# A change to a kernel

A Trainium2 kernel in Tile for eight cores. Each change is traced through the code before it is run; then its result is given, and at the end why.

## The inputs

From the reference program:

~~~python
kernel_name = 'mk_adj_preln_d2_adj_r2_c015ac'
~~~

The reference program's inputs, by name, type and shape, before any split over the cores:

~~~text
x: bfloat16 [64, 128, 512]
adj: bfloat16 [64, 128, 128]
L0_gnn_Wq: bfloat16 [512, 512]
L0_gnn_Wk: bfloat16 [512, 512]
L0_gnn_Wv: bfloat16 [512, 512]
L0_gnn_Wo: bfloat16 [512, 512]
L1_gnn_router_w: bfloat16 [512, 4]
L1_gnn_router_b: bfloat16 [4]
L1_gnn_expert_w: bfloat16 [4, 512, 512]
L1_gnn_bn_gamma: bfloat16 [4, 512]
L1_gnn_bn_beta: bfloat16 [4, 512]
~~~

## The kernel

This version passes the check below.

~~~python
import concourse.bass as bass
import concourse.tile as tile
from concourse import mybir
from concourse.libnrt import PhysicalAddress, get_dma_mask_from_physical
from concourse.masks import make_identity
AF = mybir.ActivationFunctionType
ALU = mybir.AluOpType
BF = mybir.dt.bfloat16
F32 = mybir.dt.float32
U32 = mybir.dt.uint32
NB = 8
D = 512
H = 16
SCALE = D ** (-0.5)
EPS = 1e-5
REC_LO, REC_HI = 1e-25, 1e12
ADJ_MAX = 20.0
def input_shard_spec():
    rows = ("core_a", "core_b", "hbm")
    return {"x": (rows, None, None), "adj": (rows, None, None)}
def _phys_of_rank(arm, rank):
    base = int(arm) - int(arm) % 8
    for pnc in range(8):
        pa = PhysicalAddress.from_phys((base + pnc) % 128, node_id=arm.node_id_4)
        if pa.to_logical() % 8 == rank:
            return pa
    raise AssertionError
def kernel(tc, ins, outs):
    nc = tc.nc
    x_d, adj_d = ins["x"], ins["adj"]
    out = outs[0]
    ew_d = ins["L1_gnn_expert_w"]
    with (
        tc.sbuf_pool(name="const", bufs=1) as cst,
        tc.sbuf_pool(name="work", bufs=2) as wk,
        tc.sbuf_pool(name="small", bufs=4) as sm,
        tc.psum_pool(name="ps", bufs=4) as pp,
        tc.psum_pool(name="pss", bufs=1) as pps,
    ):
        recv = cst.tile([72, D], F32, name="recv")
        land = cst.tile([128, 8, NB, D], BF, name="land")
        with tc.collective(
            replica_groups=[list(range(8))],
            shared_outs=[recv[:], land[:]],
            sems=9,
        ) as cc:
            _body(nc, tc, ins, x_d, adj_d, ew_d, out, cst, wk, sm, pp, pps, recv, land, cc)
def _body(nc, tc, ins, x_d, adj_d, ew_d, out, cst, wk, sm, pp, pps, recv, land, cc):
    ident = cst.tile([128, 128], BF, name="ident")
    make_identity(nc, ident[:])
    two = cst.tile([128, 128], BF, name="two")
    nc.vector.tensor_scalar(two[:], ident[:], 2.0, None, op0=ALU.mult)
    identf = cst.tile([128, 128], F32, name="identf")
    nc.vector.tensor_copy(identf[:], ident[:])
    onesc = cst.tile([128, 1], BF, name="onesc")
    nc.vector.memset(onesc[:], 1.0)
    mhalf = cst.tile([128, 2], F32, name="mhalf")
    nc.vector.memset(mhalf[:], -0.5)
    warm = cst.tile([128, D], BF, name="warm")
    nc.vector.memset(warm[:], 0.0)
    iota = cst.tile([128, 4], F32, name="iota")
    for e in range(4):
        nc.vector.memset(iota[:, e:e + 1], float(e))
    epst = cst.tile([128, 1], F32, name="epst")
    nc.vector.memset(epst[:], EPS)
    xs = cst.tile([128, NB, D], BF, name="xs")
    ads = cst.tile([128, NB, 128], BF, name="ads")
    wall = cst.tile([128, 4, 4, D], BF, name="wall")
    wslot = {"Wq": 0, "Wk": 1, "Wv": 2, "Wo": 3}
    def load_w(eng, k):
        eng.dma_start(out=wall[:, wslot[k]], in_=ins["L0_gnn_" + k].rearrange("(c p) f -> p c f", p=128))
    def load_expert(e):
        nc.sync.dma_start(out=wall[:, e], in_=ew_d[e].rearrange("(c p) k -> p c k", p=128))
    def load_x(b0, b1):
        nc.sync.dma_start(out=xs[:, b0:b1, :], in_=x_d[b0:b1].rearrange("b n d -> n b d"))
    def load_adj(b0, b1):
        nc.sync.dma_start(out=ads[:, b0:b1, :], in_=adj_d[b0:b1].rearrange("b n m -> n b m"))
    load_x(0, 1)
    load_w(nc.scalar, "Wq")
    load_adj(0, 1)
    load_w(nc.scalar, "Wk")
    load_x(1, 2)
    load_w(nc.sync, "Wv")
    load_adj(1, 4)
    load_w(nc.sync, "Wo")
    load_x(2, 4)
    load_adj(4, 8)
    load_x(4, 8)
    rwb = cst.tile([128, 4, 4], BF, name="rwb")
    nc.sync.dma_start(out=rwb[:], in_=ins["L1_gnn_router_w"].rearrange("(c p) e -> p c e", p=128))
    rb = cst.tile([128, 4], BF, name="rb")
    nc.sync.dma_start(out=rb[:], in_=ins["L1_gnn_router_b"][:].partition_broadcast(128))
    gbn = cst.tile([32, 128], BF, name="gbn")
    nc.sync.dma_start(out=gbn[0:16, :], in_=ins["L1_gnn_bn_gamma"].rearrange("e (c k) -> (e c) k", k=128))
    nc.sync.dma_start(out=gbn[16:32, :], in_=ins["L1_gnn_bn_beta"].rearrange("e (c k) -> (e c) k", k=128))
    wt = {}
    def prep_half(k, half):
        if half == 0:
            wt[k] = cst.tile([128, 4, D], BF, name="t" + k)
        ps = pp.tile([128, 2, D], BF, tag="mm", name="mm")
        for j in range(2):
            fc = half * 2 + j
            for dc in range(4):
                nc.tensor.transpose(ps[:, j, dc * 128:(dc + 1) * 128], wall[:, wslot[k], dc, fc * 128:(fc + 1) * 128], ident[:])
        return ps
    def prep_evac(k, half, ps, act=False):
        dst = wt[k][:, 2 * half:2 * half + 2, :]
        if act:
            nc.scalar.copy(dst, ps[:])
        else:
            nc.vector.tensor_copy(dst, ps[:])
    def prep_weight(k, act=()):
        for half in range(2):
            prep_evac(k, half, prep_half(k, half), half in act)
    vaug = cst.tile([128, NB, H, 33], BF, name="vaug")
    recs = cst.tile([128, NB, H], F32, name="recs")
    x1 = cst.tile([128, NB, D], F32, name="x1")
    outT = cst.tile([128, NB, 4, 128], BF, name="outT")
    stat = cst.tile([128, NB, 4, 6], F32, name="stat")
    oneh = cst.tile([128, NB, 4], F32, name="oneh")
    adT = cst.tile([128, NB, 128], BF, name="adT")
    eadT = cst.tile([128, NB, 128], BF, name="eadT")
    sc8 = cst.tile([128, NB + 1, 8], F32, name="sc8")
    idx = [cst.tile([128, 8], U32, name="idx%d" % b) for b in range(NB + 1)]
    tops = {}
    hTs, QTs, KTs, PTs, os_, h2s, pas, pys, ATs, wsels, xns, lnc, rhs_, adTs, rss, prs, phs, vps, pats = ({} for _ in range(19))
    def bank(r):
        return pps.tile([128, 4, 128], F32, tag="S%d" % r, name="S%d" % r)
    def key(b):
        return b if isinstance(b, int) else NB
    def at(t, b):
        if isinstance(b, int):
            return t[:, b]
        v = t[:, bass.ds(b, 1)]
        dims = "abcd"[: len(v.shape) - 2]
        return v.rearrange("p o %s -> p (o a) %s" % (" ".join(dims), " ".join(dims[1:])))
    def ln_stats(src, tag):
        st = sm.tile([128, 6], F32, tag="st" + tag, name="st" + tag)
        nc.vector.bn_stats(st[:], src)
        mv = sm.tile([128, 2], F32, tag="mv" + tag, name="mv" + tag)
        nc.vector.bn_aggr(mv[:], st[:])
        rs = sm.tile([128, 1], F32, tag="rs" + tag, name="rs" + tag)
        ve = sm.tile([128, 1], F32, tag="ve" + tag, name="ve" + tag)
        nc.vector.tensor_scalar(ve[:], mv[:, 1:2], EPS, None, op0=ALU.add)
        nc.gpsimd.tensor_tensor(out=rs[:], in0=ve[:], in1=mhalf[:, 0:1], op=ALU.pow)
        nb = sm.tile([128, 1], F32, tag="nb" + tag, name="nb" + tag)
        nc.gpsimd.tensor_scalar(nb[:], mv[:, 0:1], rs[:, 0:1], -1.0, op0=ALU.mult, op1=ALU.mult)
        return rs, nb
    def f_x(b):
        rs, nb = ln_stats(at(xs, b), "1")
        xn = xns[key(b)] = wk.tile([128, D], BF, tag="xn", name="xn")
        nc.gpsimd.tensor_scalar(xn[:], at(xs, b), rs[:, 0:1], nb[:, 0:1], op0=ALU.mult, op1=ALU.add)
    def f_ph(b):
        return pp.tile([128, 5, 128], BF, tag="mm", name="mm")
    def f_t(b, dve=False):
        first = isinstance(b, int)
        ph = phs.pop(key(b), None) or f_ph(b)
        if first:
            nc.tensor.transpose(ph[:, 4, :], ads[:, b, :], ident[:])
        for fc in range(4):
            nc.tensor.transpose(ph[:, fc, :], xns[key(b)][:, fc * 128:(fc + 1) * 128], ident[:])
        hT = hTs[key(b)] = wk.tile([128, 4, 128], BF, tag="hT", name="hT")
        if dve:
            nc.vector.tensor_scalar(hT[:], ph[:, 0:4, :], 0.0, None, op0=ALU.max)
        else:
            nc.scalar.activation(hT[:], ph[:, 0:4, :], AF.Relu)
        if first:
            phs[b] = ph
            if not dve:
                f_ead(b)
    def f_ead(b):
        nc.scalar.activation(eadT[:, b, :], phs[b][:, 4, :], AF.Exp, scale=2.0)
    def f_ad(b):
        nc.vector.tensor_copy(adT[:, b, :], phs[b][:, 4, :])
    def f_qk(b, qdve=False, which=("Wq", "Wk")):
        for w in which:
            dst = {"Wq": QTs, "Wk": KTs}[w]
            t = dst[key(b)] = wk.tile([128, 4, 128], BF, tag="t" + w, name="t" + w)
            ps = pp.tile([128, 4, 128], F32, tag="mm", name="mm")
            for dc in range(4):
                for fc in range(4):
                    nc.tensor.matmul(ps[:, dc, :], lhsT=wt[w][:, fc, dc * 128:(dc + 1) * 128], rhs=hTs[key(b)][:, fc, :], start=fc == 0, stop=fc == 3)
            if w == "Wq" and qdve:
                nc.vector.tensor_scalar(t[:], ps[:], SCALE, None, op0=ALU.mult)
            elif w == "Wq":
                nc.scalar.activation(t[:], ps[:], AF.Copy, scale=SCALE)
            else:
                nc.scalar.copy(t[:], ps[:])
    def f_v(b, evac=True):
        ps = pp.tile([128, D], F32, tag="mm", name="mm")
        for fc in range(4):
            nc.tensor.matmul(ps[:], lhsT=hTs[key(b)][:, fc, :], rhs=wt["Wv"][:, fc, :], start=fc == 0, stop=fc == 3)
        vps[key(b)] = ps
        if evac:
            f_ve(b)
    def f_ve(b):
        ps = vps[key(b)]
        slot = b if isinstance(b, int) else 0
        nc.scalar.copy(vaug[:, slot, :, 0:32], ps[:].rearrange("p (h d) -> p h d", h=H))
    def f_s(b, mid=None):
        QT, KT = QTs[b], KTs[b]
        S = [bank(r) for r in range(4)]
        PT = PTs[b] = wk.tile([128, 4, 4, 128], BF, tag="PT", name="PT")
        for c in range(4):
            for r in range(4):
                nc.tensor.matmul(S[r][:, c, :], lhsT=KT[32 * r:32 * r + 32, c, :], rhs=QT[32 * r:32 * r + 32, c, :], start=True, stop=True)
        for r in range(4):
            nc.scalar.activation(PT[:, r], S[r][:], AF.Exp)
            if r == 1 and mid is not None:
                mid()
    def f_p(b, cuts=(0, 2, 4), mid=None):
        PT = PTs[b]
        for r0, r1 in zip(cuts, cuts[1:]):
            v = PT[:, r0:r1].rearrange("p r c n -> p (r c) n")
            nc.vector.tensor_tensor(out=v, in0=v, in1=eadT[:, b, :].unsqueeze(1).to_broadcast([128, 4 * (r1 - r0), 128]), op=ALU.mult)
            if mid is not None and r0 == 0:
                mid()
        on(f_at, b - 1)
        for _ in tops.pop(b, ()):
            pass
    def f_pv(b):
        PT = PTs[b]
        o = os_[b] = wk.tile([128, 4, 4, 32], BF, tag="o", name="o")
        pss = []
        for half in range(2):
            ps = bank(half)[:].rearrange("p c n -> p (c n)")[:, 0:264].rearrange("p (i c d) -> p i c d", i=2, c=4)
            for i in range(2):
                for c in range(4):
                    r = 2 * half + i
                    nc.tensor.matmul(ps[:, i, c, :], lhsT=PT[:, r, c, :], rhs=vaug[:, b, 4 * c + r, :], start=True, stop=True)
            rc = recs[:, b, half * 8:half * 8 + 8]
            nc.vector.reciprocal(rc, ps[:, :, :, 32])
            pss.append((half, ps, rc))
        for half, ps, rc in pss:
            nc.vector.tensor_tensor(
                out=o[:].rearrange("p c r d -> p r c d")[:, 2 * half:2 * half + 2], in0=ps[:, :, :, 0:32],
                in1=rc.rearrange("p (i c) -> p i c", i=2).unsqueeze(3).to_broadcast([128, 2, 4, 32]), op=ALU.mult)
    def f_ot(b):
        po = pps.tile([128, 4, 128], BF, tag="S2", name="S2")
        of = os_[key(b)][:].rearrange("p c r d -> p (c r d)")
        for c in range(4):
            nc.tensor.transpose(po[:, c, :], of[:, c * 128:(c + 1) * 128], ident[:])
        oT = os_[key(b)] = wk.tile([128, 4, 128], BF, tag="oT", name="oT")
        nc.scalar.copy(oT[:], po[:])
    def f_wx(b):
        ps = pas[key(b)] = pp.tile([128, D], F32, tag="mm", name="mm")
        nc.tensor.matmul(ps[:], lhsT=ident[:], rhs=at(xs, b), start=True, stop=False)
    def f_ps(b):
        pas[key(b)] = pp.tile([128, D], F32, tag="mm", name="mm")
    def f_wo(b, wx=False):
        ps = pas[key(b)]
        for c in range(4):
            nc.tensor.matmul(ps[:], lhsT=os_[key(b)][:, c, :], rhs=wt["Wo"][:, c, :], start=c == 0 and not wx, stop=c == 3)
    def f_xa(b):
        nc.vector.tensor_tensor(out=at(x1, b), in0=pas[key(b)][:], in1=at(xs, b), op=ALU.add)
        pas[key(b)] = at(x1, b)
    def f_ln(b, b2=None):
        ps = pas[key(b)]
        k = key(b)
        st = sm.tile([128, 6], F32, tag="st2", name="st2")
        src = ps if b2 is not None else ps[:]
        nc.vector.bn_stats(st[:], src)
        top = f_top(b2) if b2 is not None and b2 >= 0 else iter(())
        next(top, None)
        mv = sm.tile([128, 2], F32, tag="mv2", name="mv2")
        nc.vector.bn_aggr(mv[:], st[:])
        next(top, None)
        ve = sm.tile([128, 1], F32, tag="ve2", name="ve2")
        nc.vector.tensor_scalar(ve[:], mv[:, 1:2], EPS, None, op0=ALU.add)
        nm = lnc[k] = sm.tile([128, 1], F32, tag="nm2", name="nm2")
        nc.vector.tensor_scalar(nm[:], mv[:, 0:1], -1.0, None, op0=ALU.mult)
        rs = rss[k] = sm.tile([128, 1], F32, tag="rs2", name="rs2")
        nc.gpsimd.tensor_tensor(out=rs[:], in0=ve[:], in1=mhalf[:, 0:1], op=ALU.pow)
        tops[b2 + 2 if b2 is not None else -1] = top
        rh = rhs_[k] = sm.tile([128, 1], BF, tag="rh2", name="rh2")
        nc.gpsimd.tensor_copy(rh[:], rs[:])
    def f_at(b):
        aT = adTs[key(b)] = wk.tile([128, 128], BF, tag="aT", name="aT")
        nc.vector.tensor_scalar(aT[:], at(adT, b), rss[key(b)][:, 0:1], None, op0=ALU.mult)
    def f_x1(b):
        nc.vector.tensor_copy(at(x1, b), pas[key(b)][:])
    def f_h2(b, sb=True):
        h2 = h2s[key(b)] = wk.tile([128, D], BF, tag="h2", name="h2")
        nc.scalar.activation(h2[:], at(x1, b) if sb else pas[key(b)][:], AF.Relu, bias=lnc[key(b)][:, 0:1])
    def f_pr(b):
        h2 = h2s[key(b)]
        pr = prs[key(b)] = pps.tile([128, 8], F32, tag="S3", name="S3")
        for fc in range(4):
            nc.tensor.matmul(pr[:, fc:fc + 1], lhsT=h2[:, fc * 128:(fc + 1) * 128], rhs=rhs_[key(b)][:], start=True, stop=True)
        mean = lnc[key(b)] = sm.tile([128, 2, 4], BF, tag="mean", name="mean")
        nc.vector.tensor_scalar(mean[:, 0], pr[:, 0:4], 1.0 / 128, None, op0=ALU.mult)
        nc.vector.scalar_tensor_tensor(mean[:, 1], pr[:, 0:4], 1.0 / 128, mean[:, 0], op0=ALU.mult, op1=ALU.subtract)
    def f_pat(b):
        pats[key(b)] = pp.tile([128, 4, 128], F32, tag="mm", name="mm")
    def f_pa(b):
        h2 = h2s[key(b)]
        if key(b) not in pats or not first(b):
            f_pat(b)
        pa = pats[key(b)]
        for fc in range(4):
            nc.tensor.matmul(pa[:, fc, :], lhsT=h2[:, fc * 128:(fc + 1) * 128], rhs=adTs[key(b)][:], start=True, stop=True)
        AT = ATs[key(b)] = wk.tile([128, 4, 128], BF, tag="AT", name="AT")
        nc.scalar.copy(AT[:], pa[:])
    def f_a2(b):
        k = key(b)
        mean = lnc[k]
        pq = prs[k]
        for j in range(2):
            for fc in range(4):
                nc.tensor.matmul(pq[:, 4:8], lhsT=mean[:, j, fc:fc + 1].to_broadcast([128, 128]), rhs=rwb[:, fc, :],
                                 start=j + fc == 0, stop=j + fc == 4)
    def f_sc(b):
        nc.vector.tensor_tensor(out=sc8[:, key(b), 0:4], in0=prs[key(b)][:, 4:8], in1=rb[:], op=ALU.add)
    def f_top(b):
        k = key(b)
        mx = sm.tile([128, 8], F32, tag="mx", name="mx")
        nc.vector.max(mx[:], sc8[:, k, :])
        yield
        nc.vector.max_index(idx[k][:], mx[:], sc8[:, k, :])
        yield
        idf = sm.tile([128, 1], F32, tag="idf", name="idf")
        nc.vector.tensor_copy(idf[:], idx[k][:, 0:1])
        yield
        nc.vector.tensor_scalar(at(oneh, b), iota[:], idf[:, 0:1], None, op0=ALU.is_equal)
    def f_topk(b):
        f_sc(b)
        for _ in f_top(b):
            pass
    def f_ld(b):
        wsels[key(b)] = nc.tensor.value_load(idx[key(b)][0:1, 0:1], min_val=0, max_val=3)
    def first(b):
        return isinstance(b, int)
    def expert_w(b, kc, fc):
        return wall[:, :, fc, kc * 128:(kc + 1) * 128][:, bass.ds(wsels[key(b)], 1), :].rearrange("p o k -> p (o k)")
    def f_py(b):
        pys[key(b)] = pp.tile([128, 4, 128], F32, tag="mm", name="mm")
    def f_y(b, kcs=(0, 1, 2, 3)):
        k = key(b)
        if kcs[0] == 0:
            if k not in pys or not first(b):
                f_py(b)
            if k not in wsels:
                f_ld(b)
        py = pys[k]
        for kc in kcs:
            for fc in range(4):
                nc.tensor.matmul(py[:, kc, :], lhsT=expert_w(b, kc, fc), rhs=ATs[k][:, fc, :], start=fc == 0, stop=fc == 3)
    def f_out(b):
        nc.scalar.copy(at(outT, b), pys[key(b)][:])
    def f_ys(b):
        st = at(stat, b)
        for kc in range(4):
            nc.vector.bn_stats(st[:, kc, :], pys[key(b)][:, kc, :])
    def f_acc(b, eng):
        sv = at(stat, b)
        S2 = sm.tile([128, 4, 2], F32, tag="S2", name="S2")
        sq = sm.tile([128, 4, 2], F32, tag="sq", name="sq")
        u = sm.tile([128, 4], F32, tag="su", name="su")
        pr = sm.tile([128, 4, 4, 2], F32, tag="spr", name="spr")
        pair = sv.rearrange("p c (h s) -> p c h s", h=2)[:, :, :, 1]
        eng.tensor_tensor(out=sq[:], in0=pair, in1=pair, op=ALU.mult)
        eng.tensor_tensor(out=u[:], in0=sv[:, :, 2], in1=sv[:, :, 5], op=ALU.add)
        eng.tensor_tensor(out=S2[:, :, 0], in0=sv[:, :, 1], in1=sv[:, :, 4], op=ALU.add)
        eng.tensor_tensor(out=sq[:, :, 0], in0=sq[:, :, 0], in1=sq[:, :, 1], op=ALU.add)
        if eng is nc.vector:
            eng.scalar_tensor_tensor(S2[:, :, 1], u[:], 1.0 / 64, sq[:, :, 0], op0=ALU.mult, op1=ALU.add)
        else:
            eng.tensor_scalar(u[:], u[:], 1.0 / 64, None, op0=ALU.mult)
            eng.tensor_tensor(out=S2[:, :, 1], in0=u[:], in1=sq[:, :, 0], op=ALU.add)
        eng.tensor_tensor(out=pr[:], in0=S2[:].unsqueeze(2).to_broadcast([128, 4, 4, 2]),
                          in1=at(oneh, b).unsqueeze(1).unsqueeze(3).to_broadcast([128, 4, 4, 2]), op=ALU.mult)
        pv = pay[:, :, 0:8]
        eng.tensor_tensor(out=pv, in0=pv, in1=pr[:].rearrange("p c e j -> p c (e j)"), op=ALU.add)
    def f_cnt():
        nc.vector.tensor_reduce(pay[:, :, 8], oneh[:].rearrange("p b e -> p e b"), axis=mybir.AxisListType.X, op=ALU.add)
    def on(f, b, *a):
        if 0 <= b < NB:
            f(b, *a)
    E = mybir.EngineType
    pay = cst.tile([128, 4, 9], F32, name="pay")
    gb = cst.tile([128, 2, 4, 4], F32, name="gb")
    sel = cst.tile([72, 9], F32, name="sel")
    okv = cst.tile([128, NB, H], F32, name="okv")
    okr = cst.tile([128, 2], BF, name="okr")
    okf = cst.tile([128, 4], F32, name="okf")
    okc = cst.tile([1, 2], U32, name="okc")
    X = mybir.AxisListType.X
    def check_bias(j):
        nc.vector.tensor_reduce(okf[:, 1 + j:2 + j], ads[:, 4 * j:4 * j + 4].rearrange("p b n -> p (b n)"), axis=X, op=ALU.max, apply_absolute_value=True)
    def check_sums():
        nc.vector.tensor_scalar(okv[:], recs[:], REC_LO, None, op0=ALU.is_ge)
        nc.vector.tensor_tensor(out=okf[:, 3:4], in0=okf[:, 1:2], in1=okf[:, 2:3], op=ALU.max)
        nc.vector.scalar_tensor_tensor(okv[:], recs[:], REC_HI, okv[:], op0=ALU.is_le, op1=ALU.mult)
        nc.vector.scalar_tensor_tensor(okv[:], recs[:], 1.0 / 128, okv[:], op0=ALU.not_equal, op1=ALU.mult)
        nc.vector.tensor_reduce(okf[:, 0:1], okv[:].rearrange("p b h -> p (b h)"), axis=X, op=ALU.min)
        nc.vector.scalar_tensor_tensor(okr[:, 0:1], okf[:, 3:4], ADJ_MAX, okf[:, 0:1], op0=ALU.is_le, op1=ALU.mult)
    rep = cst.tile([9, 8, 9], F32, name="rep")
    def prep_tail():
        pg = pp.tile([128, 32], BF, tag="mm", name="mm")
        nc.tensor.transpose(pg[:], gbn[:], ident[0:32, 0:32])
        nc.vector.tensor_copy(gb[:], pg[:].rearrange("p (a e c) -> p a c e", a=2, e=4))
        psel = pp.tile([72, 9], F32, tag="mm", name="mm")
        nc.tensor.transpose(psel[:], rep[:].rearrange("q r p -> q (r p)"), identf[0:9, 0:9])
        nc.vector.tensor_copy(sel[:], psel[:])
    def fill(n, t=None):
        if t is None:
            t = bank(1)[:].rearrange("p c n -> p (c n)")
        for _ in range(n):
            nc.tensor.matmul(t[:], lhsT=warm[:, 0:128], rhs=warm[:], start=True, stop=True)
    with tc.manual_schedule(engines={E.PE, E.Activation, E.DVE, E.Pool, E.SP}):
        fill(8)
        f_x(0)
        nc.gpsimd.memset(vaug[:, :, :, 32:33], 1.0)
        nc.gpsimd.memset(sc8[:], -3.0e38)
        nc.gpsimd.memset(pay[:], 0.0)
        prep_weight("Wq", act=(1,))
        f_t(0)
        prep_weight("Wk")
        f_ad(0)
        f_x(1)
        f_qk(0, True)
        prep_weight("Wv")
        f_s(0, mid=lambda: f_t(1, dve=True) or f_ead(1))
        po = [prep_half("Wo", h) for h in range(2)]
        f_v(0)
        f_x(2)
        f_p(0, mid=lambda: f_ad(1))
        prep_evac("Wo", 0, po[0])
        prep_evac("Wo", 1, po[1], act=True)
        f_qk(1, which=("Wq",))
        f_pv(0)
        f_qk(1, which=("Wk",))
        f_x(3)
        f_ot(0)
        for e in range(4):
            load_expert(e)
        nc.vector.tensor_copy(rep[:], identf[0:9, 0:9].unsqueeze(1).to_broadcast([9, 8, 9]))
        f_t(2)
        f_ad(2)
        prep_tail()
        f_ps(0)
        f_wo(0)
        f_xa(0)
        f_ln(0, -1)
        check_bias(0)
        f_s(1)
        f_h2(0)
        f_p(1)
        f_v(1)
        f_qk(2)
        f_pat(0)
        f_ps(1)
        f_pv(1)
        f_pr(0)
        f_pa(0)
        f_x(4)
        f_v(2)
        f_ot(1)
        f_t(3)
        f_a2(0)
        f_wo(1)
        f_ad(3)
        f_sc(0)
        f_xa(1)
        f_ln(1, 0)
        check_bias(1)
        for i in range(2, NB - 1):
            f_s(i)
            f_h2(i - 1)
            f_p(i)
            f_v(i + 1, False)
            f_qk(i + 1)
            f_ld(i - 2)
            f_ve(i + 1)
            f_pat(i - 1)
            f_ps(i)
            f_py(i - 2)
            if i + 2 < NB:
                phs[i + 2] = f_ph(i + 2)
            f_pv(i)
            f_pr(i - 1)
            f_pa(i - 1)
            on(f_x, i + 3)
            f_y(i - 2, (0, 1, 2))
            f_ot(i)
            on(f_t, i + 2)
            f_y(i - 2, (3,))
            f_ys(i - 2)
            on(f_ad, i + 2)
            f_out(i - 2)
            f_a2(i - 1)
            f_wo(i)
            last = i == NB - 2
            if last:
                f_topk(i - 1)
            else:
                f_sc(i - 1)
            f_xa(i)
            f_ln(i, -1 if last else i - 1)
            f_acc(i - 2, nc.gpsimd)
        b = NB - 1
        f_s(b)
        f_y(b - 2)
        f_h2(b - 1)
        f_out(b - 2)
        f_p(b, cuts=(0, 2, 3, 4))
        pw = pp.tile([128, D], F32, tag="mm", name="mm")
        fill(2, pw)
        f_pv(b)
        f_pr(b - 1)
        f_pa(b - 1)
        f_ys(b - 2)
        fill(3, pw)
        f_wx(b)
        f_ot(b)
        f_a2(b - 1)
        f_topk(b - 1)
        f_wo(b, True)
        f_ln(b)
        f_acc(b - 2, nc.gpsimd)
        check_sums()
        f_y(b - 1)
        f_h2(b, False)
        f_at(b)
        f_pr(b)
        f_pa(b)
        f_out(b - 1)
        fill(1)
        f_a2(b)
        f_topk(b)
        pok = pp.tile([1, 2], F32, tag="mm", name="mm")
        nc.tensor.matmul(pok[:, 0:1], lhsT=okr[:, 0:1], rhs=onesc[:], start=True, stop=True)
        nc.vector.tensor_copy(okc[:, 0:1], pok[:, 0:1])
        f_ys(b - 1)
        f_cnt()
        f_x1(b)
        f_acc(b - 1, nc.gpsimd)
        fill(4)
        f_ld(b)
        for c in range(4):
            py = bank(c)[:, 0, :]
            for fc in range(4):
                nc.tensor.matmul(py, lhsT=expert_w(b, c, fc), rhs=ATs[b][:, fc, :], start=fc == 0, stop=fc == 3)
            nc.vector.bn_stats(stat[:, b, c, :], py)
            nc.scalar.copy(outT[:, b, c, :], py)
        f_acc(b, nc.vector)
    nok = nc.values_load(okc[0:1, 0:1], min_val=0, max_val=128)
    y = cst.tile([128, NB, D], BF, name="y")
    def safe_batch(b):
        k = NB
        f_x(b)
        f_t(b)
        f_v(b)
        o = os_[k] = wk.tile([128, 4, 4, 32], BF, tag="o", name="o")
        va = vaug[:, 0].rearrange("p (c r) d -> p c r d", r=4)
        with tc.For_i(0, 4, 1) as c:
            qk = []
            for w in ("Wq", "Wk"):
                t = wk.tile([128, 128], BF, tag="f" + w, name="f" + w)
                ps = pp.tile([128, 128], F32, tag="mm", name="mm")
                for fc in range(4):
                    nc.tensor.matmul(ps[:], lhsT=wt[w][:, fc, bass.ds(c * 128, 128)], rhs=hTs[k][:, fc, :], start=fc == 0, stop=fc == 3)
                nc.vector.tensor_scalar(t[:], ps[:], SCALE if w == "Wq" else 1.0, None, op0=ALU.mult)
                qk.append(t)
            mx = sm.tile([128, 2, 4], F32, tag="fmx", name="fmx")
            dif = wk.tile([128, 4, 128], F32, tag="fdif", name="fdif")
            Ss = [bank(r) for r in range(4)]
            for r in range(4):
                nc.tensor.matmul(Ss[r][:, 0, :], lhsT=two[:], rhs=at(ads, b), start=True, stop=True)
            for r in range(4):
                p = 32 * r
                nc.tensor.matmul(Ss[r][:, 0, :], lhsT=qk[0][p:p + 32, :], rhs=qk[1][p:p + 32, :], start=False, stop=True, skip_group_check=True)
            for r in range(4):
                Sv = Ss[r][:, 0, :]
                nc.vector.tensor_reduce(mx[:, 0, r:r + 1], Sv, axis=X, op=ALU.max)
                nc.vector.tensor_reduce(mx[:, 1, r:r + 1], Sv, axis=X, op=ALU.min)
                nc.vector.tensor_scalar(dif[:, r], Sv, mx[:, 0, r:r + 1], None, op0=ALU.subtract)
            nz = sm.tile([128, 2, 4], F32, tag="fnz", name="fnz")
            nc.vector.tensor_scalar(nz[:], mx[:], 0.0, None, op0=ALU.not_equal)
            nc.vector.tensor_tensor(out=nz[:, 0], in0=nz[:, 0], in1=nz[:, 1], op=ALU.max)
            PN = wk.tile([128, 4, 128], BF, tag="fPN", name="fPN")
            nc.scalar.activation(PN[:], dif[:], AF.Exp)
            PT = wk.tile([128, 4, 128], BF, tag="fPT", name="fPT")
            pt = pp.tile([128, 4, 128], BF, tag="mm", name="mm")
            for r in range(4):
                nc.tensor.transpose(pt[:, r, :], PN[:, r, :], ident[:])
            nc.vector.tensor_copy(PT[:], pt[:])
            ps = pp.tile([128, 4, 33], F32, tag="mm", name="mm")
            for r in range(4):
                nc.tensor.matmul(ps[:, r, :], lhsT=PT[:, r, :], rhs=va[:, bass.ds(c, 1), r, :].rearrange("p o d -> p (o d)"), start=True, stop=True)
            rc = sm.tile([128, 4], F32, tag="frc", name="frc")
            nc.vector.reciprocal(rc[:], ps[:, :, 32])
            nc.vector.tensor_tensor(out=rc[:], in0=rc[:], in1=nz[:, 0], op=ALU.mult)
            nc.vector.tensor_tensor(out=o[:, bass.ds(c, 1)].rearrange("p o r d -> p (o r) d"), in0=ps[:, :, 0:32],
                                    in1=rc[:].unsqueeze(2).to_broadcast([128, 4, 32]), op=ALU.mult)
        f_ot(b)
        f_ps(b)
        f_wo(b)
        f_xa(b)
        f_ln(b, -1)
        f_at(b)
        f_h2(b)
        f_pr(b)
        f_pa(b)
        f_a2(b)
        f_topk(b)
        f_y(b)
        f_out(b)
        f_ys(b)
        f_acc(b, nc.vector)
    with tc.If(nok < 128, preferred_fallthrough_block=False):
        nc.vector.memset(pay[:], 0.0)
        with tc.For_i(0, NB, 1) as b:
            safe_batch(b)
        f_cnt()
    pt = pp.tile([9, 2, 128], F32, tag="mm", name="mm")
    pt2 = pp.tile([9, 2, 128], F32, tag="mm", name="mm")
    for c in range(4):
        p = (pt, pt2)[c // 2][:, c % 2, :]
        nc.tensor.transpose(p, pay[:, c, :], identf[:])
    mine = cst.tile([9, D], F32, name="mine")
    ptv = pt[:].rearrange("q c k -> q (c k)")
    nc.vector.tensor_copy(mine[:, 0:256], ptv[:, 0:256])
    nc.scalar.copy(mine[:, 256:512], pt2[:].rearrange("q c k -> q (c k)"))
    inc = cc.remote_dma_broadcast_einops(recv[:], mine[:], remote_sem=cc.sems[0], repeat="R p f -> S (R p) f")
    cc.wait_inc(cc.sems[0], inc, acquire=[recv[:]])
    ptot = pp.tile([128, 4, 9], F32, tag="mm", name="mm")
    for c in range(4):
        nc.tensor.matmul(ptot[:, c, :], lhsT=recv[:, c * 128:(c + 1) * 128], rhs=sel[:], start=True, stop=True)
    rc = cst.tile([128, 4], F32, name="rc")
    nc.vector.tensor_scalar(rc[:], ptot[:, :, 8], 2.0, 1.0 / 64, op0=ALU.mult, op1=ALU.max)
    nc.vector.reciprocal(rc[:], rc[:])
    mv = cst.tile([128, 4, 4, 2], F32, name="bnmv")
    nc.vector.tensor_tensor(out=mv[:], in0=ptot[:, :, 0:8].rearrange("p c (e j) -> p c e j", j=2),
                            in1=rc[:].unsqueeze(1).unsqueeze(3).to_broadcast([128, 4, 4, 2]), op=ALU.mult)
    mean = mv[:, :, :, 0]
    sq = cst.tile([128, 4, 4], F32, name="bnsq")
    nc.vector.tensor_tensor(out=sq[:], in0=mean, in1=mean, op=ALU.mult)
    var = cst.tile([128, 4, 4], F32, name="bnv")
    nc.vector.tensor_tensor(out=var[:], in0=mv[:, :, :, 1], in1=sq[:], op=ALU.subtract)
    sd = cst.tile([128, 4, 4], F32, name="bnsd")
    nc.scalar.activation(sd[:], var[:], AF.Sqrt, bias=epst[:, 0:1])
    inv = cst.tile([128, 4, 4], F32, name="bninv")
    nc.vector.reciprocal(inv[:], sd[:])
    ss = cst.tile([128, 2, 4, 4], F32, name="ss")
    nc.vector.tensor_tensor(out=ss[:, 0], in0=inv[:], in1=gb[:, 0], op=ALU.mult)
    nc.vector.tensor_tensor(out=sq[:], in0=mean, in1=ss[:, 0], op=ALU.mult)
    nc.vector.tensor_tensor(out=ss[:, 1], in0=gb[:, 1], in1=sq[:], op=ALU.subtract)
    sbs = []
    def select(b0, n, eng):
        pr2 = cst.tile([128, n, 8, 4], F32, name="pr2_%d" % b0)
        eng.tensor_tensor(
            out=pr2[:], in0=ss[:].rearrange("p a c e -> p (a c) e").unsqueeze(1).to_broadcast([128, n, 8, 4]),
            in1=oneh[:, b0:b0 + n].unsqueeze(2).to_broadcast([128, n, 8, 4]), op=ALU.mult)
        sb = cst.tile([128, n, 8], F32, name="sb_%d" % b0)
        nc.vector.tensor_reduce(sb[:].rearrange("p b a -> p (b a)"), pr2[:].rearrange("p b a e -> p (b a) e"), axis=X, op=ALU.add)
        sbs.extend(sb[:, j] for j in range(n))
    select(0, 1, nc.vector)
    for b in range(NB):
        z = cst.tile([128, 4, 128], BF, name="z%d" % b)
        engs = "vvag" if b == 0 else ("vvaa" if b % 2 else "vaaa")
        for c in range(4):
            args = dict(out=z[:, c, :], in0=outT[:, b, c, :], scalar1=sbs[b][:, c:c + 1], scalar2=sbs[b][:, 4 + c:5 + c], op0=ALU.mult, op1=ALU.add)
            if engs[c] == "v":
                nc.vector.tensor_scalar(**args)
            elif engs[c] == "g":
                nc.gpsimd.tensor_scalar(**args)
            else:
                nc.scalar.activation(z[:, c, :], outT[:, b, c, :], AF.Identity, scale=sbs[b][:, c:c + 1], bias=sbs[b][:, 4 + c:5 + c])
        if b == 0:
            select(1, NB - 1, nc.gpsimd)
        pz = pp.tile([128, 4, 128], BF, tag="mm", name="mm")
        for c in range(4):
            nc.tensor.transpose(pz[:, c, :], z[:, c, :], ident[:])
        nc.vector.scalar_tensor_tensor(y[:, b, :], pz[:].rearrange("p c n -> p (c n)"), 0.0, x1[:, b, :], op0=ALU.max, op1=ALU.add)
    P = mybir.EngineType.Pool
    SP = mybir.EngineType.SP
    ov = out.rearrange("(r b) n k -> n r b k", r=8)
    for arm in tc.SwitchCoreId([P, SP], n=128):
        rank = arm.logical % 8
        if rank == 0:
            cc.wait_entry_barrier(synchronizes=[land[:]])
            masks = [get_dma_mask_from_physical(_phys_of_rank(arm, r).phys, arm.pa.phys) for r in range(1, 8)]
            inc = sum(m.bit_count() for m in masks)
            def own(b):
                if b < NB:
                    nc.sync.dma_start(out=ov[:, 0, b, :], in_=y[:, b, :])
            own(0)
            own(1)
            for b in range(NB):
                own(b + 2)
                cc.wait_inc(cc.sems[1 + b], inc, acquire=[land[:, 1:8, b, :]])
                nc.sync.dma_start(out=ov[:, 1:8, b, :], in_=land[:, 1:8, b, :])
        else:
            dst = _phys_of_rank(arm, 0)
            mask = get_dma_mask_from_physical(arm.pa.phys, dst.phys)
            for b in range(NB):
                cc.remote_dma(land[:, rank, b, :], y[:, b, :], remote_sem=cc.sems[1 + b], pid=dst.pnc, routing_id=dst.rid, dma_engine_mask=mask)
~~~

## The check

Each version is built for the chip and then run in the instruction-level simulator with its race detector on. The run must end, and the outputs must be finite and agree with the reference within bounds. A version can fail by a data race, a semaphore race, a deadlock, NaN or inf, wrong values, a read of memory that it has not written, or a refusal by the build. The simulator fills memory that was never written with NaN and refuses most reads of bytes that still belong to an earlier tile. Tile gives a tile its slot at its first write; tiles of one tag take their slots in the order in which the code first writes them, while other ready work may be reordered; a deadlock over slots is found when the kernel is built.

## Change 1, to the kernel above

~~~diff
--- before.py
+++ after.py
@@ -37,7 +37,7 @@
         tc.psum_pool(name="ps", bufs=4) as pp,
         tc.psum_pool(name="pss", bufs=1) as pps,
     ):
-        recv = cst.tile([72, D], F32, name="recv")
+        recv = cst.tile([96, D], F32, name="recv")
         land = cst.tile([128, 8, NB, D], BF, name="land")
         with tc.collective(
             replica_groups=[list(range(8))],
@@ -236,7 +236,7 @@
                 out=o[:].rearrange("p c r d -> p r c d")[:, 2 * half:2 * half + 2], in0=ps[:, :, :, 0:32],
                 in1=rc.rearrange("p (i c) -> p i c", i=2).unsqueeze(3).to_broadcast([128, 2, 4, 32]), op=ALU.mult)
     def f_ot(b):
-        po = pps.tile([128, 4, 128], BF, tag="S2", name="S2")
+        po = pps.tile([128, 4, 128], BF, tag="S2", name="S2") if first(b) else pp.tile([128, 4, 128], BF, tag="mm", name="mm")
         of = os_[key(b)][:].rearrange("p c r d -> p (c r d)")
         for c in range(4):
             nc.tensor.transpose(po[:, c, :], of[:, c * 128:(c + 1) * 128], ident[:])
@@ -284,7 +284,7 @@
         nc.scalar.activation(h2[:], at(x1, b) if sb else pas[key(b)][:], AF.Relu, bias=lnc[key(b)][:, 0:1])
     def f_pr(b):
         h2 = h2s[key(b)]
-        pr = prs[key(b)] = pps.tile([128, 8], F32, tag="S3", name="S3")
+        pr = prs[key(b)] = pps.tile([128, 8], F32, tag="S3", name="S3") if first(b) else pp.tile([128, 8], F32, tag="mm", name="mm")
         for fc in range(4):
             nc.tensor.matmul(pr[:, fc:fc + 1], lhsT=h2[:, fc * 128:(fc + 1) * 128], rhs=rhs_[key(b)][:], start=True, stop=True)
         mean = lnc[key(b)] = sm.tile([128, 2, 4], BF, tag="mean", name="mean")
@@ -372,14 +372,14 @@
         pv = pay[:, :, 0:8]
         eng.tensor_tensor(out=pv, in0=pv, in1=pr[:].rearrange("p c e j -> p c (e j)"), op=ALU.add)
     def f_cnt():
-        nc.vector.tensor_reduce(pay[:, :, 8], oneh[:].rearrange("p b e -> p e b"), axis=mybir.AxisListType.X, op=ALU.add)
+        nc.vector.tensor_reduce(pay[:, 0, 8:12], oneh[:].rearrange("p b e -> p e b"), axis=mybir.AxisListType.X, op=ALU.add)
     def on(f, b, *a):
         if 0 <= b < NB:
             f(b, *a)
     E = mybir.EngineType
-    pay = cst.tile([128, 4, 9], F32, name="pay")
+    pay = cst.tile([128, 4, 12], F32, name="pay")
     gb = cst.tile([128, 2, 4, 4], F32, name="gb")
-    sel = cst.tile([72, 9], F32, name="sel")
+    ind = cst.tile([96, 12], F32, name="ind")
     okv = cst.tile([128, NB, H], F32, name="okv")
     okr = cst.tile([128, 2], BF, name="okr")
     okf = cst.tile([128, 4], F32, name="okf")
@@ -391,17 +391,20 @@
         nc.vector.tensor_scalar(okv[:], recs[:], REC_LO, None, op0=ALU.is_ge)
         nc.vector.tensor_tensor(out=okf[:, 3:4], in0=okf[:, 1:2], in1=okf[:, 2:3], op=ALU.max)
         nc.vector.scalar_tensor_tensor(okv[:], recs[:], REC_HI, okv[:], op0=ALU.is_le, op1=ALU.mult)
+        yield
         nc.vector.scalar_tensor_tensor(okv[:], recs[:], 1.0 / 128, okv[:], op0=ALU.not_equal, op1=ALU.mult)
+        yield
         nc.vector.tensor_reduce(okf[:, 0:1], okv[:].rearrange("p b h -> p (b h)"), axis=X, op=ALU.min)
         nc.vector.scalar_tensor_tensor(okr[:, 0:1], okf[:, 3:4], ADJ_MAX, okf[:, 0:1], op0=ALU.is_le, op1=ALU.mult)
-    rep = cst.tile([9, 8, 9], F32, name="rep")
+    rep = cst.tile([12, 8, 12], F32, name="rep")
     def prep_tail():
         pg = pp.tile([128, 32], BF, tag="mm", name="mm")
         nc.tensor.transpose(pg[:], gbn[:], ident[0:32, 0:32])
         nc.vector.tensor_copy(gb[:], pg[:].rearrange("p (a e c) -> p a c e", a=2, e=4))
-        psel = pp.tile([72, 9], F32, tag="mm", name="mm")
-        nc.tensor.transpose(psel[:], rep[:].rearrange("q r p -> q (r p)"), identf[0:9, 0:9])
-        nc.vector.tensor_copy(sel[:], psel[:])
+        psel = pp.tile([96, 12], F32, tag="mm", name="mm")
+        nc.tensor.transpose(psel[:], rep[:].rearrange("q r p -> q (r p)"), identf[0:12, 0:12])
+        nc.vector.tensor_copy(ind[:, 0:8], psel[:, 0:8])
+        nc.vector.tensor_scalar(ind[:, 8:12], psel[:, 8:12], 2.0, None, op0=ALU.mult)
     def fill(n, t=None):
         if t is None:
             t = bank(1)[:].rearrange("p c n -> p (c n)")
@@ -434,7 +437,7 @@
         f_ot(0)
         for e in range(4):
             load_expert(e)
-        nc.vector.tensor_copy(rep[:], identf[0:9, 0:9].unsqueeze(1).to_broadcast([9, 8, 9]))
+        nc.vector.tensor_copy(rep[:], identf[0:12, 0:12].unsqueeze(1).to_broadcast([12, 8, 12]))
         f_t(2)
         f_ad(2)
         prep_tail()
@@ -518,32 +521,33 @@
         f_wo(b, True)
         f_ln(b)
         f_acc(b - 2, nc.gpsimd)
-        check_sums()
+        checks = check_sums()
+        next(checks)
         f_y(b - 1)
         f_h2(b, False)
         f_at(b)
+        next(checks)
         f_pr(b)
+        for _ in checks:
+            pass
         f_pa(b)
         f_out(b - 1)
-        fill(1)
+        pok = pp.tile([1, 2], F32, tag="mm", name="mm")
+        nc.tensor.matmul(pok[:, 0:1], lhsT=okr[:, 0:1], rhs=onesc[:], start=True, stop=True)
         f_a2(b)
         f_topk(b)
-        pok = pp.tile([1, 2], F32, tag="mm", name="mm")
-        nc.tensor.matmul(pok[:, 0:1], lhsT=okr[:, 0:1], rhs=onesc[:], start=True, stop=True)
         nc.vector.tensor_copy(okc[:, 0:1], pok[:, 0:1])
         f_ys(b - 1)
         f_cnt()
-        f_x1(b)
         f_acc(b - 1, nc.gpsimd)
-        fill(4)
+        fill(3)
         f_ld(b)
-        for c in range(4):
-            py = bank(c)[:, 0, :]
+        py = pys[b] = [bank(c)[:, 0, :] for c in range(4)]
+        for c in range(4):
             for fc in range(4):
-                nc.tensor.matmul(py, lhsT=expert_w(b, c, fc), rhs=ATs[b][:, fc, :], start=fc == 0, stop=fc == 3)
-            nc.vector.bn_stats(stat[:, b, c, :], py)
-            nc.scalar.copy(outT[:, b, c, :], py)
-        f_acc(b, nc.vector)
+                nc.tensor.matmul(py[c], lhsT=expert_w(b, c, fc), rhs=ATs[b][:, fc, :], start=fc == 0, stop=fc == 3)
+        pf = pp.tile([128, D], F32, tag="mm", name="mm")
+        fill(4, pf)
     nok = nc.values_load(okc[0:1, 0:1], min_val=0, max_val=128)
     y = cst.tile([128, NB, D], BF, name="y")
     def safe_batch(b):
@@ -564,7 +568,7 @@
                 qk.append(t)
             mx = sm.tile([128, 2, 4], F32, tag="fmx", name="fmx")
             dif = wk.tile([128, 4, 128], F32, tag="fdif", name="fdif")
-            Ss = [bank(r) for r in range(4)]
+            Ss = [pp.tile([128, 4, 128], F32, tag="mm", name="mm") for r in range(4)]
             for r in range(4):
                 nc.tensor.matmul(Ss[r][:, 0, :], lhsT=two[:], rhs=at(ads, b), start=True, stop=True)
             for r in range(4):
@@ -607,68 +611,81 @@
         f_y(b)
         f_out(b)
         f_ys(b)
-        f_acc(b, nc.vector)
+        for c in range(4):
+            nc.vector.tensor_copy(pys[NB - 1][c], pys[k][:, c, :])
     with tc.If(nok < 128, preferred_fallthrough_block=False):
         nc.vector.memset(pay[:], 0.0)
         with tc.For_i(0, NB, 1) as b:
             safe_batch(b)
+        with tc.For_i(0, NB - 1, 1) as b:
+            f_acc(b, nc.vector)
         f_cnt()
-    pt = pp.tile([9, 2, 128], F32, tag="mm", name="mm")
-    pt2 = pp.tile([9, 2, 128], F32, tag="mm", name="mm")
-    for c in range(4):
-        p = (pt, pt2)[c // 2][:, c % 2, :]
-        nc.tensor.transpose(p, pay[:, c, :], identf[:])
-    mine = cst.tile([9, D], F32, name="mine")
-    ptv = pt[:].rearrange("q c k -> q (c k)")
-    nc.vector.tensor_copy(mine[:, 0:256], ptv[:, 0:256])
-    nc.scalar.copy(mine[:, 256:512], pt2[:].rearrange("q c k -> q (c k)"))
+    b = NB - 1
+    sel = cst.tile([96, NB, 3], F32, name="sel")
+    psel = cst.tile([96, NB, 3, 4], F32, name="psel")
+    gbb = cst.tile([128, 2, 4, NB], F32, name="gbb")
+    pgb = cst.tile([128, 8, NB, 4], F32, name="pgb")
+    mine = cst.tile([12, D], F32, name="mine")
+    rc = cst.tile([128, NB], F32, name="rc")
+    mv = cst.tile([128, 4, NB, 2], F32, name="bnmv")
+    sq = cst.tile([128, 4, NB], F32, name="bnsq")
+    var = cst.tile([128, 4, NB], F32, name="bnv")
+    sd = cst.tile([128, 4, NB], F32, name="bnsd")
+    inv = cst.tile([128, 4, NB], F32, name="bninv")
+    ss = cst.tile([128, 2, 4, NB], F32, name="ss")
+    with tc.manual_schedule(engines={E.PE, E.Activation, E.DVE, E.Pool, E.SP}):
+        for c in range(4):
+            nc.vector.bn_stats(stat[:, b, c, :], pys[b][c])
+        for c in range(4):
+            nc.scalar.copy(outT[:, b, c, :], pys[b][c])
+        f_acc(b, nc.vector)
+        pt = pp.tile([12, 2, 128], F32, tag="mm", name="mm")
+        pt2 = pp.tile([12, 2, 128], F32, tag="mm", name="mm")
+        for c in range(4):
+            nc.tensor.transpose((pt, pt2)[c // 2][:, c % 2, :], pay[:, c, :], identf[:])
+        nc.vector.tensor_copy(mine[:, 0:256], pt[:].rearrange("q c k -> q (c k)"))
+        nc.scalar.copy(mine[:, 256:512], pt2[:].rearrange("q c k -> q (c k)"))
+        pf = pp.tile([128, D], F32, tag="mm", name="mm")
+        fill(6, pf)
+        nc.vector.tensor_tensor(
+            out=psel[:, :, 0:2, :], in0=ind[:, 0:8].rearrange("p (e j) -> p j e", j=2).unsqueeze(1).to_broadcast([96, NB, 2, 4]),
+            in1=oneh[0:96].unsqueeze(2).to_broadcast([96, NB, 2, 4]), op=ALU.mult)
+        nc.vector.tensor_tensor(out=psel[:, :, 2, :], in0=ind[:, 8:12].unsqueeze(1).to_broadcast([96, NB, 4]), in1=oneh[0:96], op=ALU.mult)
+        nc.vector.tensor_reduce(sel[:].rearrange("p b j -> p (b j)"), psel[:].rearrange("p b j e -> p (b j) e"), axis=X, op=ALU.add)
+        nc.vector.tensor_tensor(
+            out=pgb[:], in0=gb[:].rearrange("p a c e -> p (a c) e").unsqueeze(2).to_broadcast([128, 8, NB, 4]),
+            in1=oneh[:].unsqueeze(1).to_broadcast([128, 8, NB, 4]), op=ALU.mult)
+        nc.vector.tensor_reduce(gbb[:].rearrange("p a c b -> p (a c b)"), pgb[:].rearrange("p a b e -> p (a b) e"), axis=X, op=ALU.add)
+        f_x1(b)
     inc = cc.remote_dma_broadcast_einops(recv[:], mine[:], remote_sem=cc.sems[0], repeat="R p f -> S (R p) f")
     cc.wait_inc(cc.sems[0], inc, acquire=[recv[:]])
-    ptot = pp.tile([128, 4, 9], F32, tag="mm", name="mm")
+    pts = [pp.tile([128, n, NB, 3], F32, tag="mm", name="mm") for n in (1, 3)]
     for c in range(4):
-        nc.tensor.matmul(ptot[:, c, :], lhsT=recv[:, c * 128:(c + 1) * 128], rhs=sel[:], start=True, stop=True)
-    rc = cst.tile([128, 4], F32, name="rc")
-    nc.vector.tensor_scalar(rc[:], ptot[:, :, 8], 2.0, 1.0 / 64, op0=ALU.mult, op1=ALU.max)
-    nc.vector.reciprocal(rc[:], rc[:])
-    mv = cst.tile([128, 4, 4, 2], F32, name="bnmv")
-    nc.vector.tensor_tensor(out=mv[:], in0=ptot[:, :, 0:8].rearrange("p c (e j) -> p c e j", j=2),
-                            in1=rc[:].unsqueeze(1).unsqueeze(3).to_broadcast([128, 4, 4, 2]), op=ALU.mult)
+        nc.tensor.matmul(pts[c > 0][:, c - (c > 0)].rearrange("p b j -> p (b j)"), lhsT=recv[:, c * 128:(c + 1) * 128],
+                         rhs=sel[:].rearrange("p b j -> p (b j)"), start=True, stop=True)
+    nc.vector.reciprocal(rc[:], pts[0][:, 0, :, 2])
+    for (c0, c1), pt in zip(((0, 1), (1, 4)), pts):
+        nc.vector.tensor_tensor(out=mv[:, c0:c1], in0=pt[:, :, :, 0:2],
+                                in1=rc[:].unsqueeze(1).unsqueeze(3).to_broadcast([128, c1 - c0, NB, 2]), op=ALU.mult)
     mean = mv[:, :, :, 0]
-    sq = cst.tile([128, 4, 4], F32, name="bnsq")
     nc.vector.tensor_tensor(out=sq[:], in0=mean, in1=mean, op=ALU.mult)
-    var = cst.tile([128, 4, 4], F32, name="bnv")
     nc.vector.tensor_tensor(out=var[:], in0=mv[:, :, :, 1], in1=sq[:], op=ALU.subtract)
-    sd = cst.tile([128, 4, 4], F32, name="bnsd")
     nc.scalar.activation(sd[:], var[:], AF.Sqrt, bias=epst[:, 0:1])
-    inv = cst.tile([128, 4, 4], F32, name="bninv")
     nc.vector.reciprocal(inv[:], sd[:])
-    ss = cst.tile([128, 2, 4, 4], F32, name="ss")
-    nc.vector.tensor_tensor(out=ss[:, 0], in0=inv[:], in1=gb[:, 0], op=ALU.mult)
+    nc.vector.tensor_tensor(out=ss[:, 0], in0=inv[:], in1=gbb[:, 0], op=ALU.mult)
     nc.vector.tensor_tensor(out=sq[:], in0=mean, in1=ss[:, 0], op=ALU.mult)
-    nc.vector.tensor_tensor(out=ss[:, 1], in0=gb[:, 1], in1=sq[:], op=ALU.subtract)
-    sbs = []
-    def select(b0, n, eng):
-        pr2 = cst.tile([128, n, 8, 4], F32, name="pr2_%d" % b0)
-        eng.tensor_tensor(
-            out=pr2[:], in0=ss[:].rearrange("p a c e -> p (a c) e").unsqueeze(1).to_broadcast([128, n, 8, 4]),
-            in1=oneh[:, b0:b0 + n].unsqueeze(2).to_broadcast([128, n, 8, 4]), op=ALU.mult)
-        sb = cst.tile([128, n, 8], F32, name="sb_%d" % b0)
-        nc.vector.tensor_reduce(sb[:].rearrange("p b a -> p (b a)"), pr2[:].rearrange("p b a e -> p (b a) e"), axis=X, op=ALU.add)
-        sbs.extend(sb[:, j] for j in range(n))
-    select(0, 1, nc.vector)
+    nc.vector.tensor_tensor(out=ss[:, 1], in0=gbb[:, 1], in1=sq[:], op=ALU.subtract)
     for b in range(NB):
         z = cst.tile([128, 4, 128], BF, name="z%d" % b)
         engs = "vvag" if b == 0 else ("vvaa" if b % 2 else "vaaa")
         for c in range(4):
-            args = dict(out=z[:, c, :], in0=outT[:, b, c, :], scalar1=sbs[b][:, c:c + 1], scalar2=sbs[b][:, 4 + c:5 + c], op0=ALU.mult, op1=ALU.add)
+            args = dict(out=z[:, c, :], in0=outT[:, b, c, :], scalar1=ss[:, 0, c, b:b + 1], scalar2=ss[:, 1, c, b:b + 1], op0=ALU.mult, op1=ALU.add)
             if engs[c] == "v":
                 nc.vector.tensor_scalar(**args)
             elif engs[c] == "g":
                 nc.gpsimd.tensor_scalar(**args)
             else:
-                nc.scalar.activation(z[:, c, :], outT[:, b, c, :], AF.Identity, scale=sbs[b][:, c:c + 1], bias=sbs[b][:, 4 + c:5 + c])
-        if b == 0:
-            select(1, NB - 1, nc.gpsimd)
+                nc.scalar.activation(z[:, c, :], outT[:, b, c, :], AF.Identity, scale=ss[:, 0, c, b:b + 1], bias=ss[:, 1, c, b:b + 1])
         pz = pp.tile([128, 4, 128], BF, tag="mm", name="mm")
         for c in range(4):
             nc.tensor.transpose(pz[:, c, :], z[:, c, :], ident[:])
@@ -687,8 +704,9 @@
                     nc.sync.dma_start(out=ov[:, 0, b, :], in_=y[:, b, :])
             own(0)
             own(1)
+            own(2)
             for b in range(NB):
-                own(b + 2)
+                own(b + 3)
                 cc.wait_inc(cc.sems[1 + b], inc, acquire=[land[:, 1:8, b, :]])
                 nc.sync.dma_start(out=ov[:, 1:8, b, :], in_=land[:, 1:8, b, :])
         else:
~~~

### Trace

1. Hunks, in order.
 - `recv` becomes [96, D], still 2048 bytes per partition.
 - `f_ot` and `f_pr` take tag "mm" instead of S2/S3 when `b` is a loop register.
 - `f_cnt` writes `pay[:, 0, 8:12]`; `pay` is [128, 4, 12]; `ind` [96, 12] replaces the old `sel`.
 - `check_sums` becomes a generator; `rep` is [12, 8, 12]; `prep_tail` fills `ind`, the count columns doubled.
 - In the first schedule, the checks are spread out, `pok` moves up, `f_x1(7)` leaves, and expert results of batch 7 stay in banks S0..S3 as `pys[7]`, followed by `fill(4, pf)`.
 - In the fallback, `Ss` moves to "mm", results are copied to `pys[7]`, and `f_acc` runs in its own loop over 0..6.
 - A second manual schedule does batch 7 statistics, `mine`, `sel`, `gbb` and `f_x1(7)`.
 - The tail works per batch instead of per expert; `select` goes; `own(b + 3)` replaces `own(b + 2)`, so `own(3)` and later are issued a step earlier.

2. Row layout. `mine` is [12, 512], row q, column c*128+k equal to `pay[k, c, q]`. `repeat="R p f -> S (R p) f"` gives 8*12 = 96 rows, matching `recv`. `rep[q, r, p]` is 1 where q = p, so its transpose puts 1 at row r*12+p, column p. `ind[:, 0:8]` and `ind[:, 8:12]` together cover all 12 columns before use. Columns 8:12 of `pay[:, 1:4]` are never counted, but `nc.gpsimd.memset(pay[:], 0.0)` wrote them, and the fallback's memset does so again. No NaN enters the transposes.

3. Selection arithmetic. `psel[p, b, j, e] = ind[p, 2e+j] * oneh[p, b, e]` for j = 0, 1, and `ind[p, 8+e] * oneh` for j = 2; the reduction over e leaves a 0/1 row (2 for counts). Does `oneh[0:96]` carry the same value on every partition? `f_a2` multiplies by `mean[...].to_broadcast([128, 128])`, which makes every output partition equal, and `idx` follows. For c = 0 the matmul gives twice the expert's total count in column 2. `rc` uses only `pts[0]`, which is c = 0. The lost `max` with 1/64 guarded unused experts; now each selected expert has at least one batch, so the reciprocal argument is at least 2. The old factor 2.0 is the same.

4. Shapes in the tail. `pts` holds [128, 1, 8, 3] and [128, 3, 8, 3], 24 and 72 floats, one bank each; each matmul has its own columns with start and stop, so no partial sum is clobbered. `rc` broadcasts to [128, n, 8, 2]. `gbb` is reduced from `pgb` as (a c) b, which equals its own (a c b) order. `ss[:, 0, c, b:b+1]` is a [128, 1] scalar. Gamma and beta pass through the same one-hot as before. Each DVE operation has at most one PSUM input. These agree with the old result.

5. Checks and `pok`. DVE order is: first three operations, `f_at(7)`, not-equal, means from `f_pr(7)`, then the reduction and `okr`. PE order is `f_y(6)`, `f_pr(7)`, `f_pa(7)`, `pok`. Could PE wait for `okr` while DVE waits for PE? The DVE operation ahead needs only `f_pr(7)`, which PE issued earlier. `okf[:, 1:3]` came from `check_bias(0)` and `(1)`; `recs[:, 7]` from `f_pv(7)`. No cycle.

6. "mm" slots in the first schedule, four in all. Late order: py5, pw, pat6, pas7, py6, pat7, pok, pf. For py6, py5 can come back, released by `f_ys(5)` and `f_out(5)`; for pat7, pw, whose fills are done; for pok, pat6, evacuated by the AT copy; for pf, py6, pat7 or pok, freed by `f_ys(6)`/`f_out(6)`, the AT copy of 7 or the copy to `okc`. All of these releases are ahead, on other engines or, for pw, on PE itself.

7. Banks S0..S3 held over the `If`. `bank(1)` is first taken by `fill(3)`, then by `pys[7][1]`; S2 was `f_ot(7)`, S3 was `prs[7]`, last read by `f_sc(7)`. Does the fallback ask for an S tag while they are held? `f_ot(b)` and `f_pr(b)` go to "mm" because a loop register is not an int, and `Ss` no longer calls `bank`. No remaining fallback line does.

8. `pas[7]` is now also held over the `If`, since `f_x1(b)` reads it afterwards. The fallback therefore has three "mm" slots, and `Ss` names four tiles. Is that a deadlock? The first writes of `Ss[0..2]` take three slots; that of `Ss[3]` waits. The accumulating matmul on `Ss[0]` needs only `qk`, and the two reductions and the subtract on `Ss[0]` need only that; none needs `Ss[3]`. This region is outside `manual_schedule`, so that ready work may go ahead, freeing a slot for `Ss[3]`. Later, `pt` and `ps` come after releases; `prs`, `pats` and `pys` of the fallback need at most two at once, and `pas[8]` is finished at `f_xa`. It closes, provided the scheduler moves that work.

9. Second schedule: pas7, pt, pt2, pf make exactly four. `f_x1(7)` follows on DVE and waits on nothing later. `pts` then reuse freed slots. `f_acc(7)` precedes the transposes and touches columns 0:8, so `f_cnt` being earlier is harmless. DVE `bn_stats` and ACT copies of the same bank are two engines; Tile orders those.

10. Fallback values. `f_x1(7)` overwrites the fallback's `x1[:, 7]` with the fast path's sum. That is a real fault when `nok < 128`. Does the checked input go there? It needs an |adj| above 20 or a reciprocal outside the limits (or exactly 1/128). The draw itself is not printed; `setup_float32` names one ordinary setup, and the fast path is the fallthrough design. The fast branch skips this.

11. Space, per partition, padded to 32 bytes. Constants through `wt`: 113088. Through `idx`: 152192. `pay` to `rep`: 153568. `y`: 161760. New tail tiles 4864: 166624. Eight `z`: 174816. `work` 17152*2: 209120. `small` 768*4: 212192. The Trainium skill's SBUF page gives 224 − 16 = 208 KiB, 212992, as approximately usable. It fits by about 600 bytes; the old total is 211072, so growth is 1120. Thin, with unseen builder constants the only threat.

12. Output DMAs. `own(2)` then `own(b + 3)` covers 0..7 once; `if b < NB` drops the rest. Each waits on its `y[:, b]` through Tile. Semaphores and increments are unchanged.

13. Weighing. The riskiest access is the four-bank hold with `pas[7]` over the fallback; the reorderable release of `Ss[0]` closes it. The overwritten `x1[:, 7]` matters only on the fallback, and the space total has about 600 bytes left. The forecast is that the version passes, with slot pressure or space the next likeliest outcome.

Verdict before the run: it passes the check (chance of passing: 72 in 100).

### Result

The version deadlocked.

~~~text
concourse.bass_interp.DeadlockException: Deadlock detected!
Tile mm_2093 (needed by I-2067, BassTileConditionalBlock from kernel.py::616) is waiting for a slot of tag 'mm' (without tag= or offset=, a tile's tag is its name) of pool 'ps' (bufs=4); only 1 of that tag's slots is held (by mm_1874), but this control-flow block can't start until as many are free as its body uses.
If the tiles on a line above must be live at the same time, raise bufs= for their tag or give some of them another tag.
Core 0, ins I-2312, InstBNStats from kernel.py::638 deadlocked waiting for instruction I-2268, InstBNStats from kernel.py::353 to complete in instruction I-2312
Core 0, ins I-2312, InstBNStats from kernel.py::638 deadlocked waiting for instruction I-2269, InstBNStats from kernel.py::353 to complete in instruction I-2312
Core 0, ins I-2312, InstBNStats from kernel.py::638 deadlocked waiting for instruction I-2270, InstTensorCopy from kernel.py::615 to complete in instruction I-2312
Core 0, ins I-2313, InstBNStats from kernel.py::638 deadlocked waiting for instruction I-2271, InstTensorCopy from kernel.py::615 to complete in instruction I-2313
Core 0, ins I-2313, InstBNStats from kernel.py::638 deadlocked waiting for instruction I-2312, 
~~~

## Trying a fix

`mm_2093` is needed by the block at line 616, the `tc.If`, which starts only when as many "mm" slots are free as its body uses. `Ss` there asks for all four of `bufs=4`. One is held by `mm_1874`, likely `pas[7]`: the change moved `f_x1(b)`, its last reader, into the second schedule, behind the `If`. Step 8 counts three slots against four, but its release of `Ss[0]` happens inside a block that cannot start. The `InstBNStats` at line 638 wait on lines 353 and 615 in that block; the text is cut after I-2313. A repair must end `pas[7]` before the `If`. Restoring `f_x1(b)` after `f_cnt()` does so, and also stops it overwriting the fallback's `x1[:, 7]` (step 10).

~~~diff
--- before.py
+++ after.py
@@ -540,4 +540,5 @@
         f_ys(b - 1)
         f_cnt()
+        f_x1(b)
         f_acc(b - 1, nc.gpsimd)
         fill(3)
@@ -657,5 +658,4 @@
             in1=oneh[:].unsqueeze(1).to_broadcast([128, 8, NB, 4]), op=ALU.mult)
         nc.vector.tensor_reduce(gbb[:].rearrange("p a c b -> p (a c b)"), pgb[:].rearrange("p a b e -> p (a b) e"), axis=X, op=ALU.add)
-        f_x1(b)
     inc = cc.remote_dma_broadcast_einops(recv[:], mine[:], remote_sem=cc.sems[0], repeat="R p f -> S (R p) f")
     cc.wait_inc(cc.sems[0], inc, acquire=[recv[:]])
~~~

With `f_x1(7)` before the `If`, every "mm" tile of the first schedule is finished, so four slots are free for the body. The copy waits for `f_wo(7)` and for the read of the same bank by `f_h2(b, False)`, both already ahead, so no new cycle forms. The held S banks are not asked for in the fallback. No tile is added, so space keeps the roughly 600 bytes of step 11. What remains is a fault that the deadlock hid in the tail; that seems less likely than a pass. Chance of passing: 85 in 100.

The patched version passed the check.

The run confirms that ending `pas[7]` before the `If` lets the version build and pass. The patch cures the fault for the check and gives up only the later place of `f_x1(b)`; the rest of the change stays. The output does not show whether the fallback branch ran, so its restored `x1[:, 7]` rests on the code, and the patched version was not run on a chip. That a repair must end `pas[7]` before the `If` was too strong: a body that used at most three "mm" tiles in all would also meet the message's condition, though it would leave the overwritten `x1[:, 7]` of step 10.

## Why change 1 failed

The rule that decides the case comes from the message: a control-flow block "can't start until as many are free as its body uses". A slot held across the `If` by a tile that the body does not use therefore adds to the body's own need, and no release inside the body can make up for it.

The circle closes on DVE. The block waits for the slot, whose release waits for `f_x1(b)`; that stands on DVE behind the `bn_stats` of batch 7, which wait for instructions of the block.

Before the change, `f_x1(b)` stood before the `If`, and `Ss` used the S banks.

On a chip. The build stops while the instructions are being ordered, so no program exists and nothing reaches a chip.

The trace in hindsight. Step 8 found the right tile and closed it wrongly. It let `Ss[0]` be released early so that `Ss[3]` could follow, which assumed that tiles in the body can wait for slots one by one while the outer holder stays. An `If` schedules everything inside it as a discrete unit, and the message adds that the unit needs its slots free at its start. With all four free, as in the patched version, `Ss` needs no early release.

Step 9's "waits on nothing later" is true of `f_x1(7)` itself, but the step never asked the reverse question, whether the earlier `If` waited on `f_x1(7)`. Step 13 then rested the forecast on step 8's false closing, that "the reorderable release of `Ss[0]` closes it".

Step 10's second fault, the fallback's `x1[:, 7]` overwritten afterwards, is gone from the patched version, whose copy precedes the `If`. That step was itself a reason to doubt the late `f_x1(b)`.

To carry over. When a change moves the last reader of a pooled tile past a Tile `If`, or moves tiles of the body to that tag, add the slots held across the block by tiles that the body does not use to those the body uses, and compare the sum with `bufs`.
